# A change to a kernel

A Trainium2 kernel in raw Bass. Each change is traced through the code before it is run; then its result is given, and at the end why.

## The inputs

The reference program's inputs, by name, type and shape:

~~~text
x: float32 [16, 256, 128]
ctx_768: float32 [16, 64, 96]
L0_xattn_Wq: float32 [128, 512]
L0_xattn_Wk: float32 [96, 512]
L0_xattn_Wv: float32 [96, 512]
L0_xattn_Wout: float32 [512, 128]
L0_xattn_bout: float32 [128]
L0_ffn_W_router: float32 [128, 8]
L0_ffn_W_gate: float32 [8, 128, 256]
L0_ffn_b_gate: float32 [8, 256]
L0_ffn_W_up: float32 [8, 128, 256]
L0_ffn_b_up: float32 [8, 256]
L0_ffn_W_out: float32 [8, 256, 128]
L0_ffn_b_out: float32 [8, 128]
~~~

## The kernel

This version passes the check below. Parts that the changes do not touch are left out, as marked.

~~~python
from contextlib import ExitStack
import concourse.bass as bass
from concourse import mybir
F32 = mybir.dt.float32
F32R = mybir.dt.float32r
U32 = mybir.dt.uint32
ALU = mybir.AluOpType
ACT = mybir.ActivationFunctionType
AX_X = mybir.AxisListType.X
P = 128
EPS = 1e-5
NORM_EPS = 1e-8
def xattn_moe_kernel(nc, x, ctx_in, Wq, Wk, Wv, Wout, bout, Wr, Wg, bg, Wu, bu, Wo, bo, out):
    NB, SEQ, D = x.shape
    _, J, CD = ctx_in.shape
    INNER = Wq.shape[1]
    DH = 64
    H = INNER // DH
    HP = H // 2
    E, _, M = Wg.shape
    MC = M // P
    TOK = 512
    KT = TOK // P
    BT = TOK // SEQ
    NT = NB * SEQ // TOK
    CH = E * MC
    HB = H // 2
    SCALE = DH ** -0.5
    LAG = 3
    WB_PARTS = ((0, 1), (1, 4), (4, 8))
    NHB = 4
    PAIR = 2 * BT * J
    assert D == P and CH == 16 and J * 2 == P and TOK == 512 and NT % 2 == 0 and E == 8 and BT == 2
    x_t = x.rearrange("(t b) (s p) d -> t p (b s) d", b=BT, p=P)
    out_t = out.rearrange("(t b) (s p) d -> t p (b s) d", b=BT, p=P)
    ctxT_dram = [nc.dram_tensor(f"ctxT_{n}_scratch", (CD, (NT + 1) * BT * J), F32, kind="Internal").ap() for n in ("hi", "lo")]
    w_dram = nc.dram_tensor("expert_weights_scratch", (E, TOK), F32, kind="Internal").ap()
    with ExitStack() as stack:
        def sb(name, shape, dt=F32):
            return stack.enter_context(nc.sbuf_tensor(name, shape, dt))
        def sem(name):
            return stack.enter_context(nc.semaphore(name))
# ... lines 43 to 63 left out
        x_raw = sb("x_raw", [P, 2, KT, D])
# ... lines 65 to 83 left out
        b_hi = sb("b_hi", [P, BT, HP, D], F32R)
        b_lo = sb("b_lo", [P, BT, HP, D], F32R)
# ... lines 86 to 89 left out
        pT_hi = sb("pT_hi", [P, HP, TOK], F32R)
        pT_lo = sb("pT_lo", [P, HP, TOK], F32R)
        ctxT_hi = pT_hi[0:CD, :, :].rearrange("p q n -> p (q n)")[:, 0:NB * J]
        ctxT_lo = pT_lo[0:CD, :, :].rearrange("p q n -> p (q n)")[:, 0:NB * J]
        ot_sb = sb("ot_sb", [P, TOK])
# ... lines 95 to 121 left out
        def gate_sb(c):
            return ffn_tmp[:, c % 2, :]
        def gw_sb(c):
            return ffn_tmp[:, 2 + c % 2, :]
        def h_sb(c):
            return ffn_tmp[:, 4 + c % 2, :]
        def bank(name):
            return stack.enter_context(nc.psum_tensor(name, [P, 512], F32))
        gate_ps = [bank("gate_ps0"), bank("gate_ps1")]
        up_ps = [bank("up_ps0"), bank("up_ps1")]
        y_ps = bank("y_ps")
        T_ps = bank("T_ps")
        S_ps = bank("S_ps")
        O_ps = bank("O_ps")
        names = (
            "x_loaded wq_loaded wk_loaded wv_loaded wout_loaded ctx_loaded small_loaded ffn_w_loaded bo_loaded ident_ready prep_T wqT_read wkT_read wvT_read "
            "prep_ctx_T prep_ctx_hi prep_ctx_lo ctxc_lo_done prep_fold prep_fold_hi prep_fold_lo ctxT_saved ctxc_loaded bgu_T bgu_ready "
            "w_hi_ready w_lo_ready wr_hi_ready wr_ready bo_hi_ready bo_lo_ready bo_ready iota_ready half_ready "
            "ln1_stats ln1_pow ln1_rstd xn_ready xT_ready xT_hi xT_lo "
            "a_ready a_hi_done a_lo_done b_ready b_hi_done b_lo_done b_moved "
            "s_ready s_maxed s_sub exp_done sums_done inv_done norm_done pT_ready pT_hi_done pT_lo_done "
            "ot_ready ot_read ott_ready x1_ready ln2_stats ln2_pow ln2_rstd xn2_ready "
            "x2T_ready x2T_hi x2T_lo router_ready route_step w_steps logits_ready route_exp w_ready wT_ready wT_done "
            "w_saved wb_loaded0 wb_loaded1 wb_loaded2 "
# ... lines 146 to 148 left out
        S = {n: sem(n) for n in names}
        def wait(eng, name, value):
            if not isinstance(value, int) or value > 0:
                eng.wait_ge(S[name], value)
        def live(t):
            return t is not None and (not isinstance(t, int) or 0 <= t < NT)
        def first(t):
            return isinstance(t, int) and t == 0
        def prologue(t):
            return isinstance(t, int) and t < 2
        def ahead(t):
            return t if isinstance(t, int) else t % NT
        def walk(eng, step):
            for half, c in PROLOGUE:
                if half == 0:
                    step(-2, c, 0)
                elif half == 1:
                    step(-1, c, 1, early_on=False)
                else:
                    step(-1, c, 1, main_on=False)
            for c in range(5):
                step(0, c, 0)
            with eng.Fori(0, NT // 2 - 1) as pair:
                T = pair * 2
                for c in range(5, CH):
                    step(T, c, 0)
                for c in range(CH):
                    step(T + 1, c, 1)
                for c in range(5):
                    step(T + 2, c, 0)
            for c in range(5, CH):
                step(NT - 2, c, 0)
            for c in range(CH):
                step(NT - 1, c, 1)
            for c in range(5):
                step(NT, c, 0)
        PROLOGUE = ((0, 8), (0, 9), (2, 3), (0, 10), (0, 11), (0, 12), (2, 4), (2, 7), (0, 13), (0, 14), (0, 15),
                    *((1, c) for c in range(7)), (2, 8), (2, 9), (1, 7), (2, 10), (2, 11), (1, 8), (2, 12),
                    (1, 9), (1, 10), (1, 11), (2, 13), (1, 12), (1, 13), (2, 14), (1, 14), (1, 15), (2, 15))
        def as_f32(ap):
            return ap.bitcast(F32)
        def folded(n):
            return (S_ps, O_ps, gate_ps[0], gate_ps[1])[n][0:CD, :].rearrange("p (q d) -> p q d", d=D)
        def a_bank(tile, q):
            return ((O_ps, S_ps, up_ps[0], up_ps[1]) if prologue(tile) else (O_ps, S_ps) * 2)[q]
        def xT_bank(tile):
            return up_ps[1] if prologue(tile) and not first(tile) else T_ps
        def s_bank(tile, k):
            return up_ps[0] if prologue(tile) and k % 2 else S_ps
        def b_bank(tile, q):
            return gate_ps[q] if prologue(tile) else O_ps
        def pT_bank(k):
            return (T_ps, O_ps)[k % 2]
        block = stack.enter_context(nc.Block())
        @block.sync
        def _(sp):
            sp.dma_start(probs[:, 0, :, :].rearrange("p h j -> p (h j)"), Wq).then_inc(S["wq_loaded"], 16)
            sp.dma_start(probs[0:CD, 1, :, :].rearrange("p h j -> p (h j)"), Wk).then_inc(S["wk_loaded"], 16)
            sp.dma_start(x1[:, :, :, :].rearrange("p a k d -> p (a k d)")[:, 0:8 * CD].rearrange("p (s c) -> p s c", c=CD),
                         ctx_in.rearrange("b j c -> (b j) c").rearrange("(s p) c -> p s c", p=P)
                         ).then_inc(S["ctx_loaded"], 16)
            sp.dma_start(x_raw[:, 0, :, :], x_t[0]).then_inc(S["x_loaded"], 16)
            sp.dma_start(probs[0:CD, 2, :, :].rearrange("p h j -> p (h j)"), Wv).then_inc(S["wv_loaded"], 16)
            sp.dma_start(probs[:, 3, :, :].rearrange("p h j -> p (h j)").rearrange("p (s d) -> p s d", d=D),
                         Wout.rearrange("(s p) d -> p s d", p=P)).then_inc(S["wout_loaded"], 16)
            sp.dma_start(bgu_raw[0:CH, :], bg.rearrange("e (m p) -> (e m) p", p=P)).then_inc(S["small_loaded"], 16)
            sp.dma_start(bgu_raw[CH:2 * CH, :], bu.rearrange("e (m p) -> (e m) p", p=P)).then_inc(S["small_loaded"], 16)
            sp.dma_start(bout_col[:, :], bout.rearrange("(d a) -> d a", a=1)).then_inc(S["small_loaded"], 16)
            sp.dma_start(wr_raw[:, :], Wr).then_inc(S["small_loaded"], 16)
            for n in range(3):
                sp.dma_start(bo_raw[n * E:(n + 1) * E, :], bo).then_inc(S["bo_loaded"], 16)
            sp.dma_start(wb[:, 0:4, :].rearrange("p a n -> p (a n)").rearrange("p (e m) -> p e m", e=E),
                         Wg.rearrange("e p m -> p e m")).then_inc(S["ffn_w_loaded"], 16)
            sp.dma_start(wb[:, 4:8, :].rearrange("p a n -> p (a n)").rearrange("p (e m) -> p e m", e=E),
                         Wu.rearrange("e p m -> p e m")).then_inc(S["ffn_w_loaded"], 16)
            sp.dma_start(ffn_tmp[:, 0:4, :].rearrange("p a n -> p (a n)").rearrange("p (c d) -> p c d", d=D),
                         Wo.rearrange("e (m p) d -> p (e m) d", p=P)).then_inc(S["ffn_w_loaded"], 16)
            sp.wait_ge(S["bo_lo_ready"], 1)
            sp.dma_start(as_f32(bo_hhl[0:2 * E, :]), as_f32(bo_hi[0:2 * E, :])).then_inc(S["bo_ready"], 16)
            sp.dma_start(as_f32(bo_hhl[2 * E:3 * E, :]), as_f32(bo_lo[2 * E:3 * E, :])).then_inc(S["bo_ready"], 16)
            sp.wait_ge(S["prep_ctx_lo"], 2)
            sp.dma_start(ctxT_dram[0][:, 0:NB * J], as_f32(ctxT_hi)).then_inc(S["ctxT_saved"], 16)
            sp.dma_start(ctxT_dram[1][:, 0:NB * J], as_f32(ctxT_lo)).then_inc(S["ctxT_saved"], 16)
            sp.wait_ge(S["ctxT_saved"], 32)
            sp.dma_start(x_raw[:, 1, :, :], x_t[1]).then_inc(S["x_loaded"], 16)
            def step(T, c, odd, main_on=True, early_on=True):
                y_of, main, early = T - 1, T + 1 if main_on else None, T + 2 if early_on else None
                def index(t):
                    return t if isinstance(t, int) else sp.snap(t)
                if c == 4 and live(y_of):
                    at = index(y_of)
                    sp.wait_ge(S["y_added"], y_of + 1)
                    sp.dma_start(out_t[at], y_out[:, :, :]).then_inc(S["y_stored"], 16)
                if c == 7 and live(main) and live(T + 3):
                    at = index(ahead(T + 3))
                    sp.wait_ge(S["x1_ready"], main * 2 + 2)
                    sp.dma_start(x_raw[:, 1 - odd, :, :], x_t[at]).then_inc(S["x_loaded"], 16)
                if c in (8, 10) and live(early):
                    q = (c - 8) // 2
                    sp.wait_ge(S["b_lo_done"], early * 2 + q + 1)
                    wait(sp, "ot_ready", early * 2)
                    for b in range(BT):
                        for par in range(2):
                            for src, dst in ((bs_hi, b_hi), (bs_lo, b_lo)):
                                sp.dma_start(
                                    as_f32(dst[par * J:(par + 1) * J, b, 2 * q:2 * q + 2, :]),
                                    as_f32(src[b * J:(b + 1) * J, 4 * q:4 * q + 4, :]).rearrange(
                                        "p (n r) d -> p n r d", r=2)[:, :, par, :]).then_inc(S["b_moved"], 16)
                if c == 11 and live(early) and live(T + 3) and odd:
                    at = index(ahead(T + 3) * (BT * J))
                    sp.wait_ge(S["b_ready"], early * 2 + 2)
                    cols = slice(at, at + PAIR) if isinstance(T, int) else bass.ds(at, PAIR)
                    sp.dma_start(as_f32(ctxc_hi[:, :]), ctxT_dram[0][:, cols]).then_inc(S["ctxc_loaded"], 16)
                    sp.dma_start(as_f32(ctxc_lo[:, :]), ctxT_dram[1][:, cols]).then_inc(S["ctxc_loaded"], 16)
                if c == 14 and live(main):
                    sp.wait_ge(S["wT_done"], main * 2 + 1)
                    sp.dma_start(w_dram, wT[3 * E:4 * E, :]).then_inc(S["w_saved"], 16)
                    sp.wait_ge(S["w_saved"], main * 16 + 16)
                    if isinstance(main, int) and main == 0:
                        sp.wait_ge(S["w_lo_ready"], 2)
                    for n, (e0, e1) in enumerate(WB_PARTS):
                        if e1 == E:
                            wait(sp, "gw_done", T * CH + CH)
                        sp.dma_start(wb[:, e0:e1, :], w_dram[e0:e1, :].partition_broadcast(P)
                                     ).then_inc(S[f"wb_loaded{n}"], 16)
            walk(sp, step)
            sp.wait_ge(S["y_stored"], NT * 16)
            sp.wait_ge(S["x_loaded"], (NT + 1) * 16)
            sp.wait_ge(S["ctxc_loaded"], NT // 2 * 32)
        @block.tensor
        def _(pe):
            def mm3(o, w_h, w_l, m_h, m_l, start=True, stop=True):
                nc.tensor.matmul(o, w_h, m_h, start=start, stop=False)
                nc.tensor.matmul(o, w_h, m_l, start=False, stop=False)
                return nc.tensor.matmul(o, w_l, m_h, start=False, stop=stop)
# ... lines 284 to 318 left out
            def a_piece(early, q, ps):
                for i in range(2):
                    h = 2 * q + i
                    last = mm3(ps[:, i * PAIR:(i + 1) * PAIR], m_hi[:, h, :], m_lo[:, h, :], ctxc_hi[:, :], ctxc_lo[:, :])
                last.then_inc(S["a_ready"], 1)
            def xn_T(early):
                pe.wait_ge(S["xn_ready"], early + 1)
                for k in range(KT):
                    last = nc.tensor.transpose(xT_bank(early)[:, k * P:(k + 1) * P], xn[:, k, :], ident[:, :])
                last.then_inc(S["xT_ready"], 1)
            pe.wait_ge(S["prep_fold_lo"], 2)
            pe.wait_ge(S["ctxc_lo_done"], 1)
            for q in range(4):
                if q == 2:
                    pe.wait_ge(S["wvT_read"], 1)
                if q == 3:
                    pe.wait_ge(S["prep_ctx_lo"], 1)
                a_piece(0, q, a_bank(0, q))
            xn_T(0)
            pe.wait_ge(S["wvT_read"], 1)
            pe.wait_ge(S["wout_loaded"], 16)
            for par in range(2):
                r = par * DH
                for q in range(HP):
                    last = nc.tensor.matmul(gate_ps[par][0:CD, q * D:(q + 1) * D],
                                            yT_sb[r:r + DH, q * CD:(q + 1) * CD],
                                            probs[r:r + DH, 3, 2 * q:2 * q + 2, :].rearrange("p h j -> p (h j)"),
                                            start=True, stop=True)
                last.then_inc(S["prep_fold"], 1)
            pe.wait_ge(S["small_loaded"], 64)
            pe.wait_ge(S["xT_lo"], 1)
            nc.tensor.transpose(T_ps[:, 0:2 * CH], bgu_raw[:, :], ident[0:2 * CH, 0:2 * CH]).then_inc(S["bgu_T"], 1)
            def b_piece(early, odd_tile, q):
                w = slice(odd_tile * P, odd_tile * P + P)
                mm3(b_bank(early, q)[:, :], ctxc_hi[:, w], ctxc_lo[:, w],
                    n_hi[:, 4 * q:4 * q + 4, :].rearrange("p h d -> p (h d)"),
                    n_lo[:, 4 * q:4 * q + 4, :].rearrange("p h d -> p (h d)")).then_inc(S["b_ready"], 1)
            def scores(early, odd_tile, k):
                b = odd_tile * BT + k // 2
                w = slice(k * P, k * P + P)
                mm3(s_bank(early, k)[:, :], xnT_hi[:, w], xnT_lo[:, w], a_hi[:, b, :, :].rearrange("p h j -> p (h j)"),
                    a_lo[:, b, :, :].rearrange("p h j -> p (h j)")).then_inc(S["s_ready"], 1)
            def probs_T(a, k):
                pe.wait_ge(S["norm_done"], a * KT + k + 1)
                for q in range(HP):
                    last = nc.tensor.transpose(pT_bank(k)[:, q * P:(q + 1) * P],
                                               probs[:, k, 2 * q:2 * q + 2, :].rearrange("p h j -> p (h j)"),
                                               ident[:, :])
                last.then_inc(S["pT_ready"], 1)
            def attn_out(b):
                w = slice(b * SEQ, (b + 1) * SEQ)
                for q in range(HP):
                    last = mm3(O_ps[:, w], b_hi[:, b, q, :], b_lo[:, b, q, :], pT_hi[:, q, w], pT_lo[:, q, w],
                               start=(q == 0), stop=(q == HP - 1))
                last.then_inc(S["ot_ready"], 1)
            def step(T, c, odd, main_on=True, early_on=True):
                y_of, main, early = T - 1, T + 1 if main_on else None, T + 2 if early_on else None
                if live(T):
                    n = T * CH + c
                    rhs_h, rhs_l = xn2T_hi[:, odd, :], xn2T_lo[:, odd, :]
                    if c == 0:
                        pe.wait_ge(S["x2T_lo"], T + 1)
                    if c == 0 and isinstance(T, int) and T == 0:
                        pe.wait_ge(S["w_lo_ready"], 3)
                        pe.wait_ge(S["w_hi_ready"], 3)
                    wait(pe, "gate_done", n - 1)
                    mm3(gate_ps[c % 2][:, :], wg_hi[:, c, :], wg_lo[:, c, :], rhs_h, rhs_l).then_inc(S["gate_ready"], 1)
                    wait(pe, "h_done", n - 1)
                    mm3(up_ps[c % 2][:, :], wu_hi[:, c, :], wu_lo[:, c, :], rhs_h, rhs_l).then_inc(S["up_ready"], 1)
                t, d = (T, c - LAG) if c >= LAG else (T - 1, c - LAG + CH)
                if live(t):
                    if d == 0:
                        wait(pe, "y_read", t)
                        pe.wait_ge(S["wT_done"], t * 2 + 2)
                        if isinstance(t, int) and t == 0:
                            pe.wait_ge(S["bo_ready"], 32)
                            pe.wait_ge(S["prep_ctx_lo"], 2)
                        nc.tensor.matmul(y_ps[:, :], bo_hhl[:, :], wT_r[0:3 * E, :], start=True, stop=False)
                    pe.wait_ge(S["h_lo_done"], t * CH + d + 1)
                    mm3(y_ps[:, :], wo_hi[:, d, :], wo_lo[:, d, :], h_hi[:, d % NHB, :], h_lo[:, d % NHB, :],
                        start=False, stop=(d == CH - 1)).then_inc(S["down_done"], 1)
                if live(early):
                    if c in (5, 6) and not odd:
                        if c == 5:
                            pe.wait_ge(S["ctxc_loaded"], early * 16)
                            pe.wait_ge(S["ot_read"], early * 2)
                            pe.wait_ge(S["s_sub"], early * KT)
                        else:
                            pe.wait_ge(S["a_lo_done"], early * 2 + 2)
                        for q in (2 * (c - 5), 2 * (c - 5) + 1):
                            a_piece(early, q, a_bank(early, q))
                    if c == 7:
                        if not prologue(early):
                            pe.wait_ge(S["x1_ready"], early * 2)
                        xn_T(early)
                    if 8 <= c < 8 + KT:
                        k = c - 8
                        if k == 0:
                            pe.wait_ge(S["xT_lo"], early + 1)
                            pe.wait_ge(S["a_lo_done"], early * 2 + 4 if not odd else early * 2 + 2)
                        elif not prologue(early):
                            pe.wait_ge(S["s_sub"], early * KT + k)
                        elif k > 1:
                            pe.wait_ge(S["s_sub"], early * KT + k - 1)
                        scores(early, odd, k)
                    if c in (8, 10):
# ... lines 425 to 427 left out
                            wait(pe, "b_lo_done", early * 2)
                        elif q == 0:
                            wait(pe, "ot_read", early * 2)
                        else:
                            pe.wait_ge(S["b_lo_done"], early * 2 + 1)
                        b_piece(early, odd, q)
                if live(main):
                    if c == 0:
                        wait(pe, "wT_done", main * 2)
                        probs_T(main, 1)
                        pe.wait_ge(S["pT_lo_done"], main * KT + 1)
                        probs_T(main, 2)
                    if c == 1:
                        pe.wait_ge(S["pT_lo_done"], main * KT + 2)
                        probs_T(main, 3)
                if live(main):
                    if c == 2:
                        pe.wait_ge(S["b_moved"], main * 256 + 256)
                        pe.wait_ge(S["pT_lo_done"], main * KT + 4)
                        attn_out(0)
                    if c == 4:
                        pe.wait_ge(S["pT_lo_done"], main * KT + 4)
                        pe.wait_ge(S["ot_read"], main * 2 + 1)
                        attn_out(1)
                if c == 3 and live(y_of):
                    pe.wait_ge(S["y_read"], y_of + 1)
                    if live(main):
                        pe.wait_ge(S["pT_lo_done"], main * KT + 4)
                    for k in range(KT):
                        last = nc.tensor.transpose(T_ps[:, k * P:(k + 1) * P], yT_sb[:, k * P:(k + 1) * P], ident[:, :])
                    last.then_inc(S["yT_ready"], 1)
                if live(main):
                    if c in (4, 5):
                        b = c - 4
                        pe.wait_ge(S["ot_read"], main * 2 + b + 1)
                        if b == 0 and live(y_of):
                            pe.wait_ge(S["y_added"], y_of + 1)
                        if b == 1:
                            pe.wait_ge(S["x1_ready"], main * 2 + 1)
                        for k in (2 * b, 2 * b + 1):
                            last = nc.tensor.transpose(T_ps[:, k * P:(k + 1) * P], ot_sb[:, k * P:(k + 1) * P],
                                                       ident[:, :])
                        last.then_inc(S["ott_ready"], 1)
                    if c == 8:
# ... lines 472 to 474 left out
                        for k in range(KT):
                            last = nc.tensor.transpose(T_ps[:, k * P:(k + 1) * P], xn2[:, k, :], ident[:, :])
                        last.then_inc(S["x2T_ready"], 1)
                    if c == 11:
# ... lines 479 to 481 left out
                        if isinstance(main, int) and main == 0:
                            pe.wait_ge(S["wr_ready"], 1)
                        for k in range(KT):
                            w = slice(k * P, k * P + P)
                            o = O_ps[:, 2 * E * k:2 * E * (k + 1)]
                            nc.tensor.matmul(o, xn2T_hi[:, 1 - odd, w], wr_hl[:, :, :].rearrange("p a e -> p (a e)"),
                                             start=True, stop=False)
                            last = nc.tensor.matmul(o[:, 0:E], xn2T_lo[:, 1 - odd, w], wr_hl[:, 0, :],
                                                    start=False, stop=True)
                        last.then_inc(S["router_ready"], 1)
                    if c == 14:
                        pe.wait_ge(S["w_ready"], main + 1)
                        for k in range(KT):
                            last = nc.tensor.transpose(O_ps[0:4 * E, k * P:(k + 1) * P], wst[:, k, :], ident[:, :])
                        last.then_inc(S["wT_ready"], 1)
                if c == 15 and live(early):
                    if first(early):
                        pe.wait_ge(S["bgu_ready"], 1)
                    probs_T(early, 0)
            walk(pe, step)
        @block.scalar
        def _(act):
            copy = nc.scalar.copy
            act.wait_ge(S["prep_T"], 1)
            copy(y_out[:, :, :].rearrange("p k d -> p (k d)"), gate_ps[0][:, :]).then_inc(S["wqT_read"], 1)
            def fold_hi(n):
                act.wait_ge(S["prep_fold"], n + 1)
                dst = (m_hi, m_hi, n_hi, n_hi)[n][:, :, :].rearrange("p (q r) d -> p r q d", r=2)[:, n % 2, :, :]
                nc.scalar.mul(dst, folded(n), SCALE if n < 2 else 1.0).then_inc(S["prep_fold_hi"], 1)
            def xn_apply(early, odd):
                act.wait_ge(S["ln1_rstd"], early + 1)
                act.wait_ge(S["x_loaded"], early * 16 + 16)
                for k in range(KT):
                    last = nc.scalar.activation(xn[:, k, :], x_raw[:, odd, k, :], ACT.Identity,
                                                bias=nmr[:, k:k + 1], scale=rstd[:, k:k + 1])
                last.then_inc(S["xn_ready"], 1)
            def a_hi_part(early, q):
                act.wait_ge(S["a_ready"], early * 2 + q + 1)
                copy(a_hi[:, :, 2 * q:2 * q + 2, :].rearrange("p b h j -> p h b j"),
                     a_bank(early, q)[:, :].rearrange("p (h b j) -> p h b j", h=2, j=J)).then_inc(S["a_hi_done"], 1)
            def xT_hi_part(early):
                act.wait_ge(S["xT_ready"], early + 1)
                copy(xnT_hi[:, :], xT_bank(early)[:, :]).then_inc(S["xT_hi"], 1)
            fold_hi(0)
            fold_hi(1)
            act.wait_ge(S["prep_ctx_T"], 1)
            copy(ctxc_hi[:, :], up_ps[1][0:CD, 0:PAIR])
            copy(ctxT_hi[:, 0:512], up_ps[1][0:CD, :]).then_inc(S["prep_ctx_hi"], 1)
            xn_apply(0, 0)
            act.wait_ge(S["prep_T"], 3)
            copy(yT_sb[:, 0:HP * CD], up_ps[0][:, 0:HP * CD]).then_inc(S["wvT_read"], 1)
            for q in range(4):
                a_hi_part(0, q)
            xT_hi_part(0)
            act.wait_ge(S["prep_ctx_T"], 2)
            copy(ctxT_hi[:, 512:1024], y_ps[0:CD, :]).then_inc(S["prep_ctx_hi"], 1)
            fold_hi(2)
            fold_hi(3)
            act.wait_ge(S["bgu_T"], 1)
            copy(bgu[:, :, :].rearrange("p a c -> p (a c)"), T_ps[:, 0:2 * CH]).then_inc(S["bgu_ready"], 1)
            act.wait_ge(S["small_loaded"], 64)
            copy(wr_hl[:, 0, :], wr_raw[:, :]).then_inc(S["wr_hi_ready"], 1)
            act.wait_ge(S["bo_loaded"], 48)
            copy(bo_hi[:, :], bo_raw[:, :]).then_inc(S["bo_hi_ready"], 1)
            def hidden_hi(T, c):
                t, d = (T, c - 1) if c >= 1 else (T - 1, CH - 1)
                if live(t):
                    act.wait_ge(S["h_done"], t * CH + d + 1)
                    wait(act, "down_done", t * CH + d - NHB + 1)
                    copy(h_hi[:, d % NHB, :], h_sb(d)).then_inc(S["h_hi_done"], 1)
            def step(T, c, odd, main_on=True, early_on=True):
                y_of, main, early = T - 1, T + 1 if main_on else None, T + 2 if early_on else None
                if c == 3 and live(y_of):
                    act.wait_ge(S["down_done"], y_of * CH + CH)
                    copy(yT_sb[:, :], y_ps[:, :]).then_inc(S["y_read"], 1)
                if live(T):
                    n = T * CH + c
                    act.wait_ge(S["gate_ready"], n + 1)
                    wait(act, "gw_done", n - 1)
                    nc.scalar.activation(gate_sb(c), gate_ps[c % 2][:, :], ACT.Silu, bias=bgu[:, 0, c:c + 1]
                                         ).then_inc(S["gate_done"], 1)
                if c == 12:
                    for i in range(2):
                        if live(early):
                            act.wait_ge(S["s_sub"], early * KT + 2 * i + 2)
                            nc.scalar.activation(probs[:, 2 * i:2 * i + 2, :, :], probs[:, 2 * i:2 * i + 2, :, :],
                                                 ACT.Exp).then_inc(S["exp_done"], 1)
                        if live(main) and i == 0:
                            act.wait_ge(S["logits_ready"], main + 1)
                            nc.scalar.activation(lg_e[:, :, :], lg_d[:, :, :], ACT.Exp).then_inc(S["route_exp"], 1)
                        if i == 0:
                            hidden_hi(T, c)
                elif c != 1:
                    hidden_hi(T, c)
                if first(early) and c in (9, 10, 12):
                    if c == 9:
                        act.wait_ge(S["ffn_w_loaded"], 48)
                    w, src = ((wg_hi, wb[:, 0:4, :]), (wu_hi, wb[:, 4:8, :]), (wo_hi, ffn_tmp[:, 0:4, :]))[min(c - 9, 2)]
                    copy(w[:, :, :].rearrange("p c n -> p (c n)"), src.rearrange("p a n -> p (a n)")
                         ).then_inc(S["w_hi_ready"], 1)
                if live(early):
                    if c == 4:
                        xn_apply(early, odd)
                    if c in (5, 6) and not odd:
                        a_hi_part(early, 2 * (c - 5))
                        a_hi_part(early, 2 * (c - 5) + 1)
                    if c == 7:
                        xT_hi_part(early)
                if live(main) and c == 7:
                    act.wait_ge(S["ln2_rstd"], main + 1)
                    for k in range(KT):
                        last = nc.scalar.activation(xn2[:, k, :], x1[:, 1 - odd, k, :], ACT.Identity,
                                                    bias=nmr[:, KT + k:KT + k + 1], scale=rstd[:, KT + k:KT + k + 1])
                    last.then_inc(S["xn2_ready"], 1)
                if live(early):
                    if c in (8, 10):
                        q = (c - 8) // 2
                        act.wait_ge(S["b_ready"], early * 2 + q + 1)
                        wait(act, "b_moved", early * 256)
                        copy(bs_hi[:, 4 * q:4 * q + 4, :].rearrange("p h d -> p (h d)"), b_bank(early, q)[:, :]
                             ).then_inc(S["b_hi_done"], 1)
                for a, k, on in ((early, 0, c == 15), (main, 1, c == 0), (main, 2, c == 0), (main, 3, c == 1)):
                    if on and live(a):
                        act.wait_ge(S["pT_ready"], a * KT + k + 1)
                        copy(pT_hi[:, :, k * P:(k + 1) * P], pT_bank(k)[:, :].rearrange("p (q n) -> p q n", q=HP)
                             ).then_inc(S["pT_hi_done"], 1)
                if c == 1:
                    hidden_hi(T, c)
                if live(main):
                    if c in (2, 4):
                        b = (c - 2) // 2
                        act.wait_ge(S["ot_ready"], main * 2 + b + 1)
                        nc.scalar.activation(ot_sb[:, b * SEQ:(b + 1) * SEQ], O_ps[:, b * SEQ:(b + 1) * SEQ], ACT.Identity,
                                             bias=bout_col[:, 0:1]).then_inc(S["ot_read"], 1)
                    if c == 8:
                        act.wait_ge(S["x2T_ready"], main + 1)
                        copy(xn2T_hi[:, 1 - odd, :], T_ps[:, :]).then_inc(S["x2T_hi"], 1)
                    if c == 14:
                        act.wait_ge(S["wT_ready"], main + 1)
                        wait(act, "w_saved", main * 16)
                        copy(wT[:, :], O_ps[0:4 * E, :]).then_inc(S["wT_done"], 1)
                        copy(wT_r[:, :], O_ps[0:4 * E, :]).then_inc(S["wT_done"], 1)
            walk(act, step)
        @block.gpsimd
        def _(pool):
            nc.gpsimd.memset(ident[:, :], 0.0).then_inc(S["ident_ready"], 1)
            pool.wait_ge(S["ident_ready"], 1)
            nc.gpsimd.affine_select(out=ident[:, :], in_=ident[:, :], compare_op=ALU.not_equal, fill=1.0, base=0,
                                    pattern=[[-1, P]], channel_multiplier=1).then_inc(S["ident_ready"], 1)
            nc.gpsimd.memset(m_half[:, :], -0.5).then_inc(S["half_ready"], 1)
            nc.gpsimd.iota(iota_e[:, :, :], [[0, KT], [1, E]], base=0, channel_multiplier=0,
# ... lines 633 to 635 left out
            def w_lo(n):
                hi, lo, src = ((wg_hi, wg_lo, wb[:, 0:4, :]), (wu_hi, wu_lo, wb[:, 4:8, :]),
                               (wo_hi, wo_lo, ffn_tmp[:, 0:4, :]))[n]
                pool.wait_ge(S["w_hi_ready"], n + 1)
                nc.gpsimd.tensor_tensor(lo[:, :, :].rearrange("p c n -> p (c n)"), src.rearrange("p a n -> p (a n)"),
                                        as_f32(hi[:, :, :].rearrange("p c n -> p (c n)")), ALU.subtract
                                        ).then_inc(S["w_lo_ready"], 1)
            def ln1_rstd(early):
                pool.wait_ge(S["ln1_stats"], early * 4 + 4)
                nc.gpsimd.tensor_tensor(rstd[:, 0:KT], var_eps[:, 0:KT], m_half[:, 0:KT], ALU.pow
                                        ).then_inc(S["ln1_pow"], 1)
                pool.wait_ge(S["ln1_pow"], early + 1)
                nc.gpsimd.tensor_tensor(nmr[:, 0:KT], neg_mean[:, 0:KT], rstd[:, 0:KT], ALU.mult
                                        ).then_inc(S["ln1_rstd"], 1)
            ln1_rstd(0)
            def step(T, c, odd, main_on=True, early_on=True):
                main, early = T + 1 if main_on else None, T + 2 if early_on else None
                if live(early) and c == 4:
                    ln1_rstd(early)
                if live(main) and c == 0:
                    norm(main, 3)
                if live(T):
                    n = T * CH + c
                    for part, (e0, _) in enumerate(WB_PARTS):
                        if c == e0 * MC:
                            pool.wait_ge(S[f"wb_loaded{part}"], T * 16 + 16)
                    pool.wait_ge(S["gate_done"], n + 1)
                    wait(pool, "h_done", n - 1)
                    nc.gpsimd.tensor_tensor(gw_sb(c), gate_sb(c), wb[:, c // MC, :], ALU.mult).then_inc(S["gw_done"], 1)
                if live(early):
                    if first(early) and c == 9:
                        w_lo(0)
                    if c == 13:
                        norm(early, 0)
                    if c == 14:
                        norm(early, 1)
                    if c == 15:
                        norm(early, 2)
                if live(main):
                    if first(main) and c in (1, 2):
                        w_lo(c)
                    if c == 6:
                        w = slice(KT, 2 * KT)
                        pool.wait_ge(S["ln2_stats"], main * 4 + 4)
                        nc.gpsimd.tensor_tensor(rstd[:, w], var_eps[:, w], m_half[:, w], ALU.pow
                                                ).then_inc(S["ln2_pow"], 1)
                        pool.wait_ge(S["ln2_pow"], main + 1)
                        nc.gpsimd.tensor_tensor(nmr[:, w], neg_mean[:, w], rstd[:, w], ALU.mult
                                                ).then_inc(S["ln2_rstd"], 1)
            def norm(a, k):
                pool.wait_ge(S["inv_done"], a * 2 + k // 2 + 1)
                nc.gpsimd.tensor_tensor(probs[:, k, :, :], probs[:, k, :, :],
                                        r_inv[:, k, :].unsqueeze(2).to_broadcast([P, H, J]), ALU.mult
                                        ).then_inc(S["norm_done"], 1)
            walk(pool, step)
        @block.vector
        def _(dve):
            V = nc.vector
            def stats(src, col, ks, base, name):
# ... lines 695 to 707 left out
                V.tensor_tensor(var_eps[:, w], v_eps[:, w], m_sq[:, w], ALU.add).then_inc(S[name], 1)
            def split_lo(lo, full, hi):
                return V.tensor_tensor(lo, full, as_f32(hi), ALU.subtract)
            def a_lo_part(early, q):
                dve.wait_ge(S["a_hi_done"], early * 2 + q + 1)
                w = (slice(None), slice(None), slice(2 * q, 2 * q + 2), slice(None))
                split_lo(a_lo[w].rearrange("p b h j -> p h b j"),
                         a_bank(early, q)[:, :].rearrange("p (h b j) -> p h b j", h=2, j=J),
                         a_hi[w].rearrange("p b h j -> p h b j")).then_inc(S["a_lo_done"], 1)
            def xT_lo_part(early):
                dve.wait_ge(S["xT_hi"], early + 1)
                split_lo(xnT_lo[:, :], xT_bank(early)[:, :], xnT_hi[:, :]).then_inc(S["xT_lo"], 1)
            def ctx_lo(n):
                dve.wait_ge(S["prep_ctx_hi"], n + 1)
                w = slice(n * 512, (n + 1) * 512)
                V.tensor_tensor(ctxT_lo[:, w], (up_ps[1], y_ps)[n][0:CD, :], as_f32(ctxT_hi[:, w]), ALU.subtract
                                ).then_inc(S["prep_ctx_lo"], 1)
            def fold_lo(n):
                dve.wait_ge(S["prep_fold_hi"], n + 1)
                hi, lo = ((m_hi, m_lo), (m_hi, m_lo), (n_hi, n_lo), (n_hi, n_lo))[n]
                hi, lo = (w[:, :, :].rearrange("p (q r) d -> p r q d", r=2)[:, n % 2, :, :] for w in (hi, lo))
                V.scalar_tensor_tensor(lo, folded(n), SCALE if n < 2 else 1.0, as_f32(hi), ALU.mult, ALU.subtract
                                       ).then_inc(S["prep_fold_lo"], 1)
            def ln1_stats(early, odd):
                dve.wait_ge(S["x_loaded"], early * 16 + 16)
                wait(dve, "ln1_rstd", early)
                stats(lambda k: x_raw[:, odd, k, :], 0, range(KT), early * 4, "ln1_stats")
            dve.wait_ge(S["prep_T"], 2)
            V.tensor_copy(ot_sb[:, 0:HP * CD], gate_ps[1][:, 0:HP * CD]).then_inc(S["wkT_read"], 1)
            ln1_stats(0, 0)
            fold_lo(0)
            fold_lo(1)
            dve.wait_ge(S["prep_ctx_hi"], 1)
            V.tensor_tensor(ctxc_lo[:, :], up_ps[1][0:CD, 0:PAIR], as_f32(ctxc_hi[:, :]), ALU.subtract
                            ).then_inc(S["ctxc_lo_done"], 1)
            ctx_lo(0)
            for q in range(4):
                a_lo_part(0, q)
            xT_lo_part(0)
            ctx_lo(1)
            fold_lo(2)
            fold_lo(3)
            dve.wait_ge(S["wr_hi_ready"], 1)
            V.tensor_tensor(wr_hl[:, 1, :], wr_raw[:, :], as_f32(wr_hl[:, 0, :]), ALU.subtract).then_inc(S["wr_ready"], 1)
            dve.wait_ge(S["bo_hi_ready"], 1)
            V.tensor_tensor(bo_lo[:, :], bo_raw[:, :], as_f32(bo_hi[:, :]), ALU.subtract).then_inc(S["bo_lo_ready"], 1)
            dve.wait_ge(S["iota_ready"], 1)
            dve.wait_ge(S["bgu_ready"], 1)
            ROUTE = 8
            def step(T, c, odd, main_on=True, early_on=True):
                y_of, main, early = T - 1, T + 1 if main_on else None, T + 2 if early_on else None
                for a, k, on in ((main, 0, c == 0), (main, 1, c == 1), (main, 2, c == 1), (main, 3, c == 2)):
                    if on and live(a):
                        dve.wait_ge(S["pT_hi_done"], a * KT + k + 1)
                        split_lo(pT_lo[:, :, k * P:(k + 1) * P], pT_bank(k)[:, :].rearrange("p (q n) -> p q n", q=HP),
                                 pT_hi[:, :, k * P:(k + 1) * P]).then_inc(S["pT_lo_done"], 1)
                if c == 4 and live(y_of):
                    dve.wait_ge(S["yT_ready"], y_of + 1)
                    V.tensor_tensor(y_out[:, :, :].rearrange("p k d -> p (k d)"), T_ps[:, :],
                                    x1[:, 1 - odd, :, :].rearrange("p k d -> p (k d)"), ALU.add).then_inc(S["y_added"], 1)
                if live(main):
                    if c in (5, 6):
                        b = c - 5
                        dve.wait_ge(S["ott_ready"], main * 2 + b + 1)
                        dve.wait_ge(S["x_loaded"], main * 16 + 16)
                        V.tensor_tensor(x1[:, 1 - odd, 2 * b:2 * b + 2, :],
                                        T_ps[:, b * SEQ:(b + 1) * SEQ].rearrange("p (k d) -> p k d", d=D),
                                        x_raw[:, 1 - odd, 2 * b:2 * b + 2, :], ALU.add).then_inc(S["x1_ready"], 1)
                if live(early):
                    if c == 8 and not first(early):
                        xT_lo_part(early)
                    if c in (6, 7) and not odd:
                        a_lo_part(early, 2 * (c - 6))
                        a_lo_part(early, 2 * (c - 6) + 1)
# ... lines 782 to 789 left out
                if live(main) and c == 10:
                    dve.wait_ge(S["x2T_hi"], main + 1)
                    split_lo(xn2T_lo[:, 1 - odd, :], T_ps[:, :], xn2T_hi[:, 1 - odd, :]).then_inc(S["x2T_lo"], 1)
                if live(early) and c in (9, 11):
                    q = (c - 9) // 2
                    dve.wait_ge(S["b_hi_done"], early * 2 + q + 1)
                    w = slice(4 * q, 4 * q + 4)
                    split_lo(bs_lo[:, w, :].rearrange("p h d -> p (h d)"), b_bank(early, q)[:, :],
                             bs_hi[:, w, :].rearrange("p h d -> p (h d)")).then_inc(S["b_lo_done"], 1)
                if c == 12:
                    hidden(T, c)
                if live(main) and c == 12:
                    at = main * ROUTE
                    o = O_ps[:, 0:KT * 2 * E].rearrange("p (k a e) -> p k a e", k=KT, a=2)
                    dve.wait_ge(S["router_ready"], main + 1)
                    V.tensor_copy(lg_lo[:, :, :], o[:, :, 1, :]).then_inc(S["route_step"], 1)
# ... lines 806 to 820 left out
                if live(t):
                    dve.wait_ge(S["h_hi_done"], t * CH + d + 1)
                    split_lo(h_lo[:, d % NHB, :], h_sb(d), h_hi[:, d % NHB, :]).then_inc(S["h_lo_done"], 1)
                if live(early) and c == 3:
                    ln1_stats(early, odd)
# ... lines 826 to 866 left out
            def hidden(T, c):
                t, d = (T, c - 1) if c >= 1 else (T - 1, c - 1 + CH)
                if live(t):
                    dve.wait_ge(S["gw_done"], t * CH + d + 1)
                    dve.wait_ge(S["up_ready"], t * CH + d + 1)
                    wait(dve, "h_lo_done", t * CH + d - 1)
                    V.scalar_tensor_tensor(h_sb(d), up_ps[d % 2][:, :], bgu[:, 1, d:d + 1], gw_sb(d), ALU.add, ALU.mult
                                           ).then_inc(S["h_done"], 1)
            def sums(a, i):
                w = slice(2 * i, 2 * i + 2)
                dve.wait_ge(S["exp_done"], a * 2 + i + 1)
                V.tensor_reduce(r_sum[:, w, :], probs[:, w, :, :], AX_X, ALU.add).then_inc(S["sums_done"], 1)
                dve.wait_ge(S["sums_done"], a * 2 + i + 1)
                V.reciprocal(r_inv[:, w, :], r_sum[:, w, :]).then_inc(S["inv_done"], 1)
            walk(dve, step)
_INS = ['x', 'ctx_768', 'L0_xattn_Wq', 'L0_xattn_Wk', 'L0_xattn_Wv', 'L0_xattn_Wout', 'L0_xattn_bout',
        'L0_ffn_W_router', 'L0_ffn_W_gate', 'L0_ffn_b_gate', 'L0_ffn_W_up', 'L0_ffn_b_up', 'L0_ffn_W_out',
        'L0_ffn_b_out']
_OUTS = [((16, 256, 128), 'float32')]
def kernel(**inputs):
# ... lines 887 to 892 left out
    for name in _INS:
        a = _np.ascontiguousarray(inputs[name])
        arrays[f"in_{name}_dram"] = a
        args.append(nc.dram_tensor(f"in_{name}_dram", a.shape, _mybir.dt.from_np(a.dtype), kind="ExternalInput").ap())
    for i, (shape, dtype) in enumerate(_OUTS):
        dt = _mybir.dt.from_np(_np.dtype(dtype))
        args.append(nc.dram_tensor(f"out_{i}_dram", shape, dt, kind="ExternalOutput").ap())
# ... lines 900 to 904 left out
~~~

## The check

Each version is built for the chip and then run in the instruction-level simulator with its race detector on. The run must end, and the outputs must be finite and agree with the reference within bounds. A version can fail by a data race, a semaphore race, a deadlock, NaN or inf, wrong values, a read of memory that it has not written, or a refusal by the build. The simulator fills memory that was never written with NaN and refuses most reads of bytes that still belong to an earlier tile. The race detector takes semaphore waits and drains, with what follows from them, as order. Queue order serves between TensorE's matmuls and transposes, except in the row-tile case below; on another engine it does not order a compute instruction's write after an earlier compute instruction's read, whatever the distance. It also counts as data races, when nothing orders them, two engines on one PSUM bank and 32-partition quadrant, reads included; two matmuls from different row tiles of one tiling mode into one bank and quadrant; and two Pool instructions in which different Q7 cores both read or both write the same 16 partitions, the cores being counted from each operand's start partition. A wait on an engine's compute instruction covers its earlier compute instructions. Most reads of SBUF or PSUM bytes last written under another tensor's name are refused, padding included.

## Change 1, to the kernel above

~~~diff
--- before.py
+++ after.py
@@ -182,9 +182,7 @@
                 step(NT - 1, c, 1)
             for c in range(5):
                 step(NT, c, 0)
-        PROLOGUE = ((0, 8), (0, 9), (2, 3), (0, 10), (0, 11), (0, 12), (2, 4), (2, 7), (0, 13), (0, 14), (0, 15),
-                    *((1, c) for c in range(7)), (2, 8), (2, 9), (1, 7), (2, 10), (2, 11), (1, 8), (2, 12),
-                    (1, 9), (1, 10), (1, 11), (2, 13), (1, 12), (1, 13), (2, 14), (1, 14), (1, 15), (2, 15))
+        PROLOGUE = ((0, 8), (0, 9), (2, 3), (0, 10), (0, 11), (0, 12), (0, 13), (0, 14), (0, 15), (1, 0), (2, 4), (1, 1), (2, 7), (1, 2), (1, 3), (1, 4), (1, 5), (1, 6), (2, 8), (1, 7), (2, 9), (1, 8), (2, 10), (1, 9), (1, 10), (1, 11), (2, 11), (1, 12), (2, 12), (1, 13), (2, 13), (1, 14), (2, 14), (1, 15), (2, 15))
         def as_f32(ap):
             return ap.bitcast(F32)
         def folded(n):
@@ -197,8 +195,10 @@
             return up_ps[0] if prologue(tile) and k % 2 else S_ps
         def b_bank(tile, q):
             return gate_ps[q] if prologue(tile) else O_ps
-        def pT_bank(k):
-            return (T_ps, O_ps)[k % 2]
+        def pT_bank(tile, k):
+            return T_ps if k % 2 == 0 else y_ps if first(tile) else O_ps
+        def ot_bank(tile, b):
+            return up_ps[0] if first(tile) and b == 1 else O_ps
         block = stack.enter_context(nc.Block())
         @block.sync
         def _(sp):
@@ -217,6 +217,8 @@
             sp.dma_start(wr_raw[:, :], Wr).then_inc(S["small_loaded"], 16)
             for n in range(3):
                 sp.dma_start(bo_raw[n * E:(n + 1) * E, :], bo).then_inc(S["bo_loaded"], 16)
+            sp.wait_ge(S["x_loaded"], 16)
+            sp.dma_start(x_raw[:, 1, :, :], x_t[1]).then_inc(S["x_loaded"], 16)
             sp.dma_start(wb[:, 0:4, :].rearrange("p a n -> p (a n)").rearrange("p (e m) -> p e m", e=E),
                          Wg.rearrange("e p m -> p e m")).then_inc(S["ffn_w_loaded"], 16)
             sp.dma_start(wb[:, 4:8, :].rearrange("p a n -> p (a n)").rearrange("p (e m) -> p e m", e=E),
@@ -230,7 +232,6 @@
             sp.dma_start(ctxT_dram[0][:, 0:NB * J], as_f32(ctxT_hi)).then_inc(S["ctxT_saved"], 16)
             sp.dma_start(ctxT_dram[1][:, 0:NB * J], as_f32(ctxT_lo)).then_inc(S["ctxT_saved"], 16)
             sp.wait_ge(S["ctxT_saved"], 32)
-            sp.dma_start(x_raw[:, 1, :, :], x_t[1]).then_inc(S["x_loaded"], 16)
             def step(T, c, odd, main_on=True, early_on=True):
                 y_of, main, early = T - 1, T + 1 if main_on else None, T + 2 if early_on else None
                 def index(t):
@@ -361,14 +362,14 @@
             def probs_T(a, k):
                 pe.wait_ge(S["norm_done"], a * KT + k + 1)
                 for q in range(HP):
-                    last = nc.tensor.transpose(pT_bank(k)[:, q * P:(q + 1) * P],
+                    last = nc.tensor.transpose(pT_bank(a, k)[:, q * P:(q + 1) * P],
                                                probs[:, k, 2 * q:2 * q + 2, :].rearrange("p h j -> p (h j)"),
                                                ident[:, :])
                 last.then_inc(S["pT_ready"], 1)
-            def attn_out(b):
+            def attn_out(a, b):
                 w = slice(b * SEQ, (b + 1) * SEQ)
                 for q in range(HP):
-                    last = mm3(O_ps[:, w], b_hi[:, b, q, :], b_lo[:, b, q, :], pT_hi[:, q, w], pT_lo[:, q, w],
+                    last = mm3(ot_bank(a, b)[:, w], b_hi[:, b, q, :], b_lo[:, b, q, :], pT_hi[:, q, w], pT_lo[:, q, w],
                                start=(q == 0), stop=(q == HP - 1))
                 last.then_inc(S["ot_ready"], 1)
             def step(T, c, odd, main_on=True, early_on=True):
@@ -443,12 +444,13 @@
                 if live(main):
                     if c == 2:
                         pe.wait_ge(S["b_moved"], main * 256 + 256)
-                        pe.wait_ge(S["pT_lo_done"], main * KT + 4)
-                        attn_out(0)
+                        pe.wait_ge(S["pT_lo_done"], main * KT + (2 if first(main) else 4))
+                        attn_out(main, 0)
                     if c == 4:
                         pe.wait_ge(S["pT_lo_done"], main * KT + 4)
-                        pe.wait_ge(S["ot_read"], main * 2 + 1)
-                        attn_out(1)
+                        if not first(main):
+                            pe.wait_ge(S["ot_read"], main * 2 + 1)
+                        attn_out(main, 1)
                 if c == 3 and live(y_of):
                     pe.wait_ge(S["y_read"], y_of + 1)
                     if live(main):
@@ -497,6 +499,7 @@
                 if c == 15 and live(early):
                     if first(early):
                         pe.wait_ge(S["bgu_ready"], 1)
+                        pe.wait_ge(S["prep_ctx_lo"], 2)
                     probs_T(early, 0)
             walk(pe, step)
         @block.scalar
@@ -603,7 +606,9 @@
                 for a, k, on in ((early, 0, c == 15), (main, 1, c == 0), (main, 2, c == 0), (main, 3, c == 1)):
                     if on and live(a):
                         act.wait_ge(S["pT_ready"], a * KT + k + 1)
-                        copy(pT_hi[:, :, k * P:(k + 1) * P], pT_bank(k)[:, :].rearrange("p (q n) -> p q n", q=HP)
+                        if first(a) and k == 0:
+                            act.wait_ge(S["ctxT_saved"], 32)
+                        copy(pT_hi[:, :, k * P:(k + 1) * P], pT_bank(a, k)[:, :].rearrange("p (q n) -> p q n", q=HP)
                              ).then_inc(S["pT_hi_done"], 1)
                 if c == 1:
                     hidden_hi(T, c)
@@ -611,7 +616,7 @@
                     if c in (2, 4):
                         b = (c - 2) // 2
                         act.wait_ge(S["ot_ready"], main * 2 + b + 1)
-                        nc.scalar.activation(ot_sb[:, b * SEQ:(b + 1) * SEQ], O_ps[:, b * SEQ:(b + 1) * SEQ], ACT.Identity,
+                        nc.scalar.activation(ot_sb[:, b * SEQ:(b + 1) * SEQ], ot_bank(main, b)[:, b * SEQ:(b + 1) * SEQ], ACT.Identity,
                                              bias=bout_col[:, 0:1]).then_inc(S["ot_read"], 1)
                     if c == 8:
                         act.wait_ge(S["x2T_ready"], main + 1)
@@ -759,7 +764,7 @@
                 for a, k, on in ((main, 0, c == 0), (main, 1, c == 1), (main, 2, c == 1), (main, 3, c == 2)):
                     if on and live(a):
                         dve.wait_ge(S["pT_hi_done"], a * KT + k + 1)
-                        split_lo(pT_lo[:, :, k * P:(k + 1) * P], pT_bank(k)[:, :].rearrange("p (q n) -> p q n", q=HP),
+                        split_lo(pT_lo[:, :, k * P:(k + 1) * P], pT_bank(a, k)[:, :].rearrange("p (q n) -> p q n", q=HP),
                                  pT_hi[:, :, k * P:(k + 1) * P]).then_inc(S["pT_lo_done"], 1)
                 if c == 4 and live(y_of):
                     dve.wait_ge(S["yT_ready"], y_of + 1)
~~~

### Trace

1. Hunks in order.
 - `PROLOGUE` is reordered for all five engines.
 - `pT_bank(tile, k)` sends tile 0's odd k to `y_ps`. The new `ot_bank` sends tile 0's b=1 to `up_ps[0]`.
 - The `x_raw[:, 1]` load moves ahead of the FFN weight loads, behind a wait for `x_loaded` 16. The old load after `ctxT_saved` goes.
 - `probs_T` and `attn_out` take the tile.
 - For tile 0 the wait before `attn_out(0, 0)` drops from `pT_lo_done` 4 to 2, and `attn_out(0, 1)` loses its `ot_read` wait.
 - PE gains `prep_ctx_lo` 2 before `probs_T(0, 0)`.
 - ACT gains `ctxT_saved` 32 before its first `pT_hi` copy.
 - The ACT and DVE readers follow the new banks.

2. Entries. A (0,c) entry serves early=0; (1,c) serves main=0 with early off; (2,c) serves early=1 with main off. Counting the new list gives (0,8..15), (1,0..15), and (2,3), (2,4), (2,7..15), each once, as before. Each half keeps its own ascending order. Only cross-half order moves: (2,4) now follows (1,0), (2,7) follows (1,1), (1,7) precedes (2,9), (1,8) precedes (2,10), and (1,9..11) precede (2,11).

3. Could the early x load make `x_loaded` ambiguous? SP waits for 16 before issuing load 1, so 16 can only mean load 0. Load 2, at (1,7), waits for `x1_ready` 2. DVE increments that after (2,3), where `ln1_stats` waits for `x_loaded` 32. Increments stay separated, and the final (NT+1)*16 is unchanged. `x_raw` is its own tensor; a prep use of its second half could only be in left-out lines.

4. What did the old load order by implication? `x_loaded` 32 implied that the ctxT saves were done, and `ctxT_hi`/`ctxT_lo` alias `pT_hi`/`pT_lo`. The first overwrite is ACT's k=0 copy at (0,15), now behind `act.wait_ge(S["ctxT_saved"], 32)`. DVE's first `pT_lo` write at (1,0) waits for `pT_hi_done` 1, which follows that. The `ctxT_dram` reads at (2,11) remain behind SP's own `ctxT_saved` wait. SP reaches the saves after `bo_lo_ready` and `prep_ctx_lo` 2, both pre-walk DVE work, so ACT's new wait forms no loop.

5. `y_ps` for k=1 and 3. Its earlier content is the second ctx transpose, read by ACT and then by `ctx_lo(1)`. PE's `prep_ctx_lo` 2 at (0,15) precedes `probs_T(0, 1)` at (1,0). `probs_T(0, 3)` at (1,1) waits for `pT_lo_done` 2, so k=1 has been read by both engines. The next writer is the `bo_hhl` matmul at step(0,3), after PE waited for `pT_lo_done` 4 at (1,4). Tile 1 uses `O_ps`, and a loop expression makes `first` false, so every other tile agrees among the three engines.

6. T_ps. k=0 goes in after `bgu_ready`; k=2 waits for `pT_lo_done` 1. The first `ot_sb` transpose at (1,4) follows `pT_lo_done` 4. Nothing overlaps there.

7. Does `attn_out(0, 0)` start too early with `pT_lo_done` at 2? It reads `w` = 0:256, which are the columns of k=0 and k=1. ACT and DVE are then writing columns 256:512, disjoint bytes. Its output is `O_ps`; k=3 no longer sits there but in `y_ps`. Earlier readers of `O_ps` were `a_bank(0, 0)`, closed by `a_lo_done` 4 at (0,8). `b_moved` 256 is 16 DMAs of 16, issued at (0,8) and (0,10).

8. `attn_out(0, 1)` to `up_ps[0]` at (1,4), without `ot_read`. ACT may be reading `O_ps[:, 0:256]` meanwhile, another bank. `up_ps[0]` last held scores(0,3). `pT_lo_done` 4 requires `norm_done` 4, hence `inv_done` 2, `exp_done` 2 and ACT's wait for `s_sub` 4, so that reader has finished. Both partition and free extents stay inside one bank, and `start=(q == 0)` opens a fresh group. ACT reads it after `ot_ready` 2. The next writer is scores(1,1) at (2,9); PE waited for `ot_read` 2 at (1,5). That closes the bank on both sides.

9. Deadlock walk around (1,0) to (2,7).
 - Pool does norm(0,3), then ln1_rstd(1), needing `ln1_stats` 8 from DVE (2,3).
 - ACT copies k=1 and 2, then xn_apply(1), needing `ln1_rstd` 2. PE meanwhile goes through (1,0), which needs `pT_lo_done` 1 from DVE (1,0).
 - PE (1,1) needs `pT_lo_done` 2. DVE (1,1) takes k=1 after `pT_hi_done` 2, which ACT gave before (2,4).
 - PE (2,7) needs `xn_ready` 2 from ACT (2,4). ACT (1,1) needs `pT_ready` 4 from PE (1,1). No cycle.

10. Walk around (2,8) to (2,12).
 - PE (2,8) needs `xT_lo` 2 and `a_lo_done` 4. DVE (2,8) gets `xT_hi` 2 from ACT (2,7).
 - ACT (2,8) needs `b_ready` 3. SP (2,8) needs `b_lo_done` 3 from DVE (2,9) and then loads tile 2, which no prologue step awaits.
 - PE (1,8) follows ACT (1,7). Its DVE statistics precede; their exact line is left out, as is the s_sub block.
 - PE (2,10) needs `s_sub` 5. PE (2,11) needs `s_sub` 6 after (1,11); DVE's (1,10) needs only `x2T_hi` from ACT (1,8). The printed waits advance.

11. `b_hi` and `probs` reuse for tile 1. SP's moves at (2,8) wait for `ot_ready` 2, so both attn_outs are finished. Scores(1,0) is issued after `probs_T(0, 3)`, so DVE's overwrite of `probs`, behind `s_ready`, follows those PE reads. `xn` is rewritten after ACT observed `xT_ready` 1. `xnT_hi` is rewritten after `xT_ready` 2, which covers the tile 0 scores.

12. The lost implication: formerly DVE (2,11), reading `gate_ps[1]`, came before (1,10), so `x2T_lo` 1 covered it. Now (1,10) comes first, and step(0,1) writes `gate_ps[1]`. Is that open? PE at (2,15) waits for `norm_done` 5, hence `inv_done` 3, incremented by DVE after `exp_done` 3, which needs `s_sub` 6. The `sums` call site is left out. For Pool's norm(1,0) at (2,13) its natural place follows (2,11). PE's `w_ready` wait at (1,14) also follows DVE's routing from (1,12), whose last steps are left out. Since DVE (2,11) stands before (1,12), a signal from routing covers that read. `up_ps[1]` was released by `xT_lo` 2.

13. Router and weights. The (1,11) write of `O_ps` follows `ot_read` 2, observed at (1,5). `w_lo(1)` and `w_lo(2)` still run at (1,1) and (1,2); `wb` is replaced at (1,14) after `w_lo_ready` 2. New operands are fp32 PSUM banks touched only by PE, ACT and DVE, which is legal.

14. Weighing. No fault follows from printed lines. The riskiest access is tile 0's second attention output in `up_ps[0]`, closed by `pT_lo_done` 4 before it and `ot_read` 2 after it. Residual risk lies in left-out DVE code under the new interleaving. The forecast is a pass.

Verdict before the run: it passes the check (chance of passing: 85 in 100).

### Result

The version passed the check.

## Why change 1 passed

A near version failed with a semaphore race:

~~~text
SemaphoreRace: DVE (I-2947) waits for semaphore $100 x_loaded >= 16, which can be met by SP (I-55) (incremented it to 16) and also by SP (I-65) (incremented it to 32): on hardware the wait may pass after either.
~~~

From that version to this one:

~~~diff
--- before.py
+++ after.py
@@ -218,4 +218,5 @@
             for n in range(3):
                 sp.dma_start(bo_raw[n * E:(n + 1) * E, :], bo).then_inc(S["bo_loaded"], 16)
+            sp.wait_ge(S["x_loaded"], 16)
             sp.dma_start(x_raw[:, 1, :, :], x_t[1]).then_inc(S["x_loaded"], 16)
             sp.dma_start(wb[:, 0:4, :].rearrange("p a n -> p (a n)").rearrange("p (e m) -> p e m", e=E),
@@ -606,4 +607,6 @@
                     if on and live(a):
                         act.wait_ge(S["pT_ready"], a * KT + k + 1)
+                        if first(a) and k == 0:
+                            act.wait_ge(S["ctxT_saved"], 32)
                         copy(pT_hi[:, :, k * P:(k + 1) * P], pT_bank(a, k)[:, :].rearrange("p (q n) -> p q n", q=HP)
                              ).then_inc(S["pT_hi_done"], 1)
~~~

The easiest place to break was the tile 1 input load, now issued before the expert-weight loads and no longer behind `ctxT_saved`. It shares `x_loaded` with the tile 0 load. `ln1_stats(0, 0)` on DVE waits for `early * 16 + 16`, which is 16, and `xn_apply(0, 0)` on ACT waits for the same value.

The line that keeps this right is `sp.wait_ge(S["x_loaded"], 16)`, directly before `sp.dma_start(x_raw[:, 1, :, :], x_t[1])`. Load 1 is not issued until load 0 has given all its 16, so only load 0 can meet a wait for 16.

The near version lacked that line. It also lacked ACT's `ctxT_saved` wait, which does not touch `x_loaded`. Its message names a DVE wait for `x_loaded >= 16` that I-55 (to 16) and I-65 (to 32) could both meet; the two SP instructions are the first two x loads, since only x loads increment `x_loaded`, these two bring it to 16 and 32, and the printed code has ten SP instructions from one to the other, and the DVE wait is likely that of `ln1_stats(0, 0)`. The rule comes from the message and the check. The Trainium skill's DMA page gives the chip side: with two DMAs in flight on one semaphore, early engine completions of the second can fill the count while data of the first is missing. In the kernel before the change, SP's wait for `prep_ctx_lo` 2 kept the loads apart: DVE gives it in `ctx_lo(1)`, after `ln1_stats(0, 0)` has waited for load 0.

The moved banks hold by printed waits: `up_ps[0]` lies between `pT_lo_done` 4 and `ot_read` 2.

The trace in hindsight. Step 3 decided it: it asked whether 16 could be ambiguous and closed that with SP's wait, which is what the near run bears out. Step 8 closes the bank move by printed waits, though DVE's `s_sub` block is left out.

Step 7 is false where it says "Earlier readers of `O_ps` were `a_bank(0, 0)`": `folded(1)` is also `O_ps`, read by `fold_hi(1)` and `fold_lo(1)`. PE's wait for `prep_fold_lo` 2 closes those reads.

Step 2's list of moved cross-half orders is incomplete: (1,12) now also precedes (2,12) and (2,13), (1,13) precedes (2,13), and (1,14) precedes (2,14).

Step 12 rested on left-out lines (the `sums` call, the last routing steps) and on a guess, "its natural place". The pass settles for the checker that DVE's (2,11) read of `gate_ps[1]` is ordered before step(0,1), but not which wait orders it. Step 10 left the `s_sub` block open; the pass shows no deadlock there. Step 3's doubt about another prep use of the second half of `x_raw` is settled too, for the checker only.

To carry over. When a DMA is moved earlier and shares a semaphore with a load still in flight, check that its issue is ordered after the earlier load's full count, by its own wait or through another engine's, or a wait for that count can be met by either. Also list what the old, later place implied for other engines.
